# A change to a kernel

A Trainium2 kernel in raw Bass. Each change is traced through the code before it is run; then its result is given, and at the end why.

## The inputs

From the reference program:

~~~python
kernel_name = 'mk_hybrid_d2_jaxref_r8_a5ae06'
~~~

The reference program's inputs, by name, type and shape:

~~~text
L0_attn_a_x: float32 [4, 1024, 128]
L0_attn_a_w_qkv: float32 [128, 384]
L0_attn_a_w_out: float32 [128, 128]
L0_attn_a_b_out: float32 [128]
L0_attn_b_Wq: float32 [128, 128]
L0_attn_b_bq: float32 [128]
L0_attn_b_Wk: float32 [128, 128]
L0_attn_b_bk: float32 [128]
L0_attn_b_Wv: float32 [128, 128]
L0_attn_b_bv: float32 [128]
L0_attn_b_Wo: float32 [128, 128]
L0_attn_b_bo: float32 [128]
L0_attn_b_decay_params: float32 [16, 2]
L0_attn_b_mix_weights: float32 [16, 2]
L0_ffn_router_w: float32 [128, 8]
L0_ffn_w_in: float32 [8, 128, 128]
L0_ffn_b_in: float32 [8, 128]
L0_ffn_w_out: float32 [8, 128, 128]
L0_ffn_b_out: float32 [8, 128]
L1_attn_a_Wqkv: float32 [384, 128]
L1_attn_a_bqkv: float32 [384]
L1_attn_a_Wgate: float32 [128, 128]
L1_attn_a_bgate: float32 [128]
L1_attn_a_Wout: float32 [128, 128]
L1_attn_a_bout: float32 [128]
L1_attn_a_pos_bias: float32 [68, 16]
L1_attn_a_offsets: int32 [68]
L1_attn_b_qw: float32 [128, 128]
L1_attn_b_kw: float32 [128, 128]
L1_attn_b_vw: float32 [128, 128]
L1_attn_b_ow: float32 [128, 128]
L1_ffn_router_w: float32 [128, 8]
L1_ffn_w1: float32 [8, 128, 128]
L1_ffn_w2: float32 [8, 128, 128]
L1_ffn_shared_gate_up: float32 [128, 256]
L1_ffn_shared_down: float32 [128, 128]
L1_ffn_shared_gate_w: float32 [128, 1]
~~~

## The kernel

This version passes the check below. Parts that the changes do not touch are left out, as marked.

~~~python
import concourse.bass as bass
from concourse import mybir
from contextlib import ExitStack
fp32 = mybir.dt.float32
bf16 = mybir.dt.bfloat16
i32 = mybir.dt.int32
ALU = mybir.AluOpType
ACT = mybir.ActivationFunctionType
AX = mybir.AxisListType
B, T, D = 4, 1024, 128
H, HD = 16, 8
E = 8
P = 128
TILES = B * T // P
TPB = T // P
CH = 512
TPC = CH // P
NCH = B * T // CH
G, GH = 4, 4
PARTS = 3
ROWS = PARTS * PARTS * HD
VW = HD + 1
NEG = -1.0e30
SCALE = float(HD) ** -0.5
EPS = 1e-5
LN_D = 32
NOFF = 68
TABX = 1920
ROWX = TABX + 127
class Signal:
    def __init__(self, sem):
        self.sem, self.base = sem, 1
    def __call__(self, n):
        return self.sem, self.base + n
    def close(self, total):
        self.base += total
def hybrid_program(nc, t, out):
    ctx = ExitStack()
    with ctx:
        used = {}
        def sb(name, shape, dt=fp32, where=ctx):
            used[name] = used.get(name, 0) + 1
            name += f"_{used[name]}" if used[name] > 1 else ""
            return where.enter_context(nc.sbuf_tensor(name, shape, dt))
        def dram(name, shape, dt=fp32):
            return nc.dram_tensor(name, shape, dt, kind="Internal").ap()
        signals = {}
        def sig(name):
            if name not in signals:
                signals[name] = Signal(ctx.enter_context(nc.semaphore(name)))
                nc.sync.sem_inc(signals[name].sem, 1)
            return signals[name]
        x_sb = sb("x_sb", [P, TILES + TPC, D])
        stats = sb("stats", [P, TILES, 6])
# ... lines 55 to 61 left out
        bank = [ctx.enter_context(nc.psum_tensor(f"bank{i}", [P, CH], fp32)) for i in range(8)]
# ... lines 63 to 73 left out
        def at(ap, offset, dims):
            return bass.AP(ap.tensor, offset, dims)
        def prologue():
            W = T + 127
            with ExitStack() as mem:
# ... lines 79 to 111 left out
                LOADS = 10
                cuts = [(a, min(a + CH, W)) for a in range(0, W, CH)]
                @block.sync
                def _(sp):
# ... lines 116 to 133 left out
                def _(pool):
                    nc.gpsimd.memset(three[:], 1.0).then_inc(three_set.sem, 1)
                    nc.gpsimd.memset(V_sb[:], 1.0).then_inc(filled.sem, 1)
                    nc.gpsimd.memset(x_sb[:, TILES:TILES + TPC, :], 0.0).then_inc(filled.sem, 1)
                    nc.gpsimd.memset(meanvar[:, TILES:TILES + TPC, :], 0.0).then_inc(filled.sem, 1)
                    nc.gpsimd.memset(rstd[:, TILES:TILES + TPC], 1.0).then_inc(filled.sem, 1)
                    nc.gpsimd.memset(eps[:], EPS).then_inc(filled.sem, 1)
                @block.vector
                def _(v):
                    done = [0]
                    def step(ins):
                        done[0] += 1
                        ins.then_inc(vstep.sem, 1)
                        v.wait_ge(*vstep(done[0]))
                    v.wait_ge(*loaded(16 * LOADS))
                    step(nc.vector.tensor_scalar(clip[:], clip[:], 0.01, 0.9999, ALU.max, ALU.min))
                    nc.vector.tensor_reduce(mix_nmax[:], mixes[:], AX.X, ALU.max, negate=True).then_inc(clipped.sem, 1)
                    nc.vector.tensor_reduce(pb_nmax[:], pbT[:], AX.X, ALU.max, negate=True).then_inc(biasmax.sem, 1)
# ... lines 152 to 165 left out
                    for r in range(2):
                        for c, (a, b) in enumerate(cuts):
                            k = r * len(cuts) + c
                            v.wait_ge(*sums(k + 1))
                            nc.vector.tensor_copy(count[:, r, a:b], bank[k][0:H, 0:b - a])
# ... lines 171 to 182 left out
                def _(act):
                    act.wait_ge(*clipped(1))
                    nc.scalar.activation(lndp[:], clip[:], ACT.Ln).then_inc(logs.sem, 1)
                    nc.scalar.activation(mix_exp[:], mixes[:], ACT.Exp, bias=mix_nmax[:, 0:1]).then_inc(mixexp.sem, 1)
                    act.wait_ge(*biasmax(1))
                    nc.scalar.activation(pexp[:], pbT[:], ACT.Exp, bias=pb_nmax[:, 0:1]).then_inc(pbexp.sem, 1)
                    act.wait_ge(*logs(1))
                    for n in range(2):
                        nc.scalar.activation(power[:, n, :], dist[:], ACT.Exp, scale=lndp[:, n:n + 1]).then_inc(powers.sem, 1)
                    act.wait_ge(*esum_ready(1))
                    nc.scalar.activation(lse[:], esum[:], ACT.Ln).then_inc(lse_done.sem, 1)
                @block.tensor
                def _(pe):
                    pe.wait_ge(*loaded(16 * LOADS))
                    pe.wait_ge(*pbexp(1))
                    nc.tensor.transpose(bank[7][0:NOFF, 0:H], pexp[:], ident[0:H, 0:H]).then_inc(pexpT.sem, 1)
                    pe.wait_ge(*hot_ready(2))
                    for r in range(2):
                        for c, (a, b) in enumerate(cuts):
                            nc.tensor.matmul(bank[r * len(cuts) + c][0:96, 0:b - a], three[:], hot[:, r, a:b],
                                             start=True, stop=True).then_inc(sums.sem, 1)
        def norm_signals():
            return {n: sig("ln_" + n) for n in ("stats", "aggr", "std", "rstd", "norm", "transposed", "copied")}
        def close_norm(s):
            for n, total in (("stats", TILES // TPC), ("aggr", 1), ("std", 1), ("rstd", 1),
                             ("norm", NCH + 1), ("transposed", NCH + 1), ("copied", NCH + 1)):
                s[n].close(total)
        def vector_statistics(v, s):
            with v.Fori(0, TILES // TPC) as c:
                for k in range(TPC):
                    ins = nc.vector.bn_stats(stats[:, bass.ds(c * TPC + k, 1), :], x_sb[:, bass.ds(c * TPC + k, 1), :])
                ins.then_inc(s["stats"].sem, 1)
            v.wait_ge(*s["stats"](TILES // TPC))
            for n in range(TILES):
                ins = nc.vector.bn_aggr(meanvar[:, n, :], stats[:, n, :])
            ins.then_inc(s["aggr"].sem, 1)
            v.wait_ge(*s["std"](1))
            nc.vector.reciprocal(rstd[:, 0:TILES], rstd[:, 0:TILES]).then_inc(s["rstd"].sem, 1)
            v.wait_ge(*s["rstd"](1))
        def scalar_statistics(act, s):
            act.wait_ge(*s["aggr"](1))
            nc.scalar.activation(rstd[:, 0:TILES], meanvar[:, 0:TILES, 1], ACT.Sqrt,
                                 bias=eps[:, 0:1]).then_inc(s["std"].sem, 1)
        def vector_normalise(v, s, c, slot):
            v.wait_ge(*s["transposed"](c - 1 if not isinstance(c, int) or c > 1 else 0))
            for k in range(TPC):
                tile = c * TPC + k
                ins = nc.vector.tensor_scalar(
                    xn[:, slot, k, :], x_sb[:, tile, :] if isinstance(c, int) else x_sb[:, bass.ds(tile, 1), :],
                    meanvar[:, tile, 0:1] if isinstance(c, int) else meanvar[:, bass.ds(tile, 1), 0],
                    rstd[:, tile:tile + 1] if isinstance(c, int) else rstd[:, bass.ds(tile, 1)],
                    ALU.subtract, ALU.mult)
            ins.then_inc(s["norm"].sem, 1)
        def tensor_transpose(pe, s, c, slot):
            pe.wait_ge(*s["norm"](c + 1))
            pe.wait_ge(*s["copied"](c))
            for k in range(TPC):
                ins = nc.tensor.transpose(bank[0][:, k * P:(k + 1) * P], xn[:, slot, k, :], ident[:])
            ins.then_inc(s["transposed"].sem, 1)
        def project(cfg):
            rope, biased, gated = cfg["rope"], cfg["biased"], cfg["gated"]
            NQ = 4 if rope else 2
            with ExitStack() as mem:
# ... lines 246 to 249 left out
                turn = sb("turn", [P, 4, T], where=mem) if rope else None
                full = sb("full", [P, 2, CH], where=mem)
                direct = sb("direct", [P, 2, CH], where=mem) if rope else None
                partner = sb("partner", [P, 2, CH], where=mem) if rope else None
# ... lines 254 to 264 left out
                def v_slot(b, half, k):
                    flat = V_sb[:, :, :, :, :].rearrange("p b g n c -> p b (g n c)")
                    tile = flat[:, bass.ds(b, 1), :].rearrange("p b (g n h d) -> p b g n h d", g=G, n=TPB, h=GH)
                    return tile[:, 0, :, half * TPC + k, :, 0:HD]
                block = mem.enter_context(nc.Block())
                nloads = 1 + 2 * biased + rope
                @block.sync
                def _(sp):
# ... lines 273 to 278 left out
                    with sp.Fori(0, B) as b:
                        for half in range(2):
                            for n, dst in enumerate((q3_d, k3_d)):
                                sp.wait_ge(*lo_ready(4 * b + 2 * half + n + 1))
                                for g in range(G):
# ... lines 284 to 315 left out
                def _(act):
                    scalar_statistics(act, ln)
                    def copy_transposed(c, slot):
                        act.wait_ge(*ln["transposed"](c + 1))
                        if not isinstance(c, int):
                            act.wait_ge(*(g_made if gated else v_made)(c - 1))
                        nc.scalar.activation(xTc[:, slot, :], bank[0][:], ACT.Copy).then_inc(ln["copied"].sem, 1)
                    act.wait_ge(*loaded(16 * nloads))
                    if biased:
                        act.wait_ge(*scaled(1))
                    copy_transposed(0, 0)
                    with act.Fori(0, B) as b:
                        for half in range(2):
                            c = b * 2 + half
                            copy_transposed(c + 1, 1 - half)
                            for n in range(2):
                                m = 2 * c + n
                                if not rope:
                                    act.wait_ge(*made[n](c + 1))
                                    act.wait_ge(*r_ready(2 * c))
                                    if biased:
                                        ins = nc.scalar.activation(full[:, n, :], bank[1 + n][:], ACT.Identity,
                                                                   bias=(b_q[:, 0:1], b_qk[:, 1:2])[n],
                                                                   scale=(SCALE, 1.0)[n])
                                    else:
                                        ins = nc.scalar.activation(full[:, n, :], bank[1 + n][:], ACT.Copy,
                                                                   scale=(SCALE, 1.0)[n])
                                    ins.then_inc(f_ready.sem, 1)
                                act.wait_ge(*f_ready(m + 1))
                                act.wait_ge(*stored[half](b * (16 * 2 * G)))
                                nc.scalar.activation(split[:, half, n, 0, :], full[:, n, :], ACT.Copy).then_inc(hi_ready.sem, 1)
                            if not biased:
                                act.wait_ge(*v_made(c + 1))
                                for k in range(TPC):
                                    ins = nc.scalar.activation(v_slot(b, half, k),
                                                               bank[5][:, k * P:(k + 1) * P].rearrange("p (g h d) -> p g h d", g=G, h=GH), ACT.Copy)
                                ins.then_inc(v_out.sem, 1)
                            if gated:
                                act.wait_ge(*g_made(c + 1))
                                nc.scalar.activation(gate_sb[0][:, bass.ds(c * CH, CH)], bank[6][:], ACT.Sigmoid,
                                                     bias=b_qk[:, 2:3]).then_inc(g_out.sem, 1)
                @block.vector
                def _(v):
                    v.wait_ge(*loaded(16 * nloads))
                    if biased:
                        nc.vector.tensor_scalar(b_q[:], b_qk[:, 0:1], SCALE, None, ALU.mult).then_inc(scaled.sem, 1)
                    vector_statistics(v, ln)
                    vector_normalise(v, ln, 0, 0)
                    with v.Fori(0, B) as b:
                        for half in range(2):
                            c = b * 2 + half
                            vector_normalise(v, ln, c + 1, 1 - half)
                            if rope:
                                for n in range(2):
                                    v.wait_ge(*f_ready(2 * c))
                                    for i, dst in ((n, direct), (n + 2, partner)):
                                        v.wait_ge(*made[i](c + 1))
                                        ins = nc.vector.tensor_tensor(dst[:, n, :], bank[1 + i][:],
                                                                      turn[:, i, half * CH:(half + 1) * CH], ALU.mult)
                                    ins.then_inc(turned.sem, 1)
                            if biased:
                                v.wait_ge(*v_made(c + 1))
                                for k in range(TPC):
                                    ins = nc.vector.tensor_tensor(v_slot(b, half, k),
                                                                  bank[5][:, k * P:(k + 1) * P].rearrange("p (g h d) -> p g h d", g=G, h=GH),
                                                                  b_v[:, :].rearrange("p (g h d) -> p g h d", g=G, h=GH), ALU.add)
                                ins.then_inc(v_out.sem, 1)
                            for n in range(2):
                                m = 2 * c + n
                                v.wait_ge(*hi_ready(m + 1))
                                nc.vector.tensor_tensor(rest[:, n, 0, :], full[:, n, :], split[:, half, n, 0, :],
                                                        ALU.subtract).then_inc(r_ready.sem, 1)
                                v.wait_ge(*r_ready(m + 1))
                                nc.vector.tensor_copy(split[:, half, n, 1, :], rest[:, n, 0, :]).then_inc(mid_ready.sem, 1)
                                v.wait_ge(*mid_ready(m + 1))
                                nc.vector.tensor_tensor(split[:, half, n, 2, :], rest[:, n, 0, :], split[:, half, n, 1, :],
                                                        ALU.subtract).then_inc(lo_ready.sem, 1)
                if rope:
                    @block.gpsimd
                    def _(pool):
                        with pool.Fori(0, B) as b:
                            for half in range(2):
                                c = b * 2 + half
                                for n in range(2):
                                    pool.wait_ge(*turned(2 * c + n + 1))
                                    pool.wait_ge(*r_ready(2 * c))
                                    nc.gpsimd.tensor_tensor(full[:, n, :], direct[:, n, :], partner[:, n, :],
                                                            ALU.add).then_inc(f_ready.sem, 1)
            close_norm(ln)
            for s, n in ((loaded, 16 * nloads), (scaled, int(biased)), (v_made, NCH), (g_made, NCH * gated),
                         (v_out, NCH), (g_out, NCH * gated), (turned, 2 * NCH * rope), (f_ready, 2 * NCH),
                         (hi_ready, 2 * NCH), (r_ready, 2 * NCH), (mid_ready, 2 * NCH), (lo_ready, 2 * NCH),
                         (stored[0], 16 * 2 * G * B), (stored[1], 16 * 2 * G * B)):
                s.close(n)
            for s in made:
                s.close(NCH)
        def attend(cfg):
            kind = cfg["kind"]
            full = kind == "decay"
            adds = kind == "sparse"
            STEPS = G * B
            def key_tiles(I):
                if full:
                    return list(range(TPB))
                return [0] + [j for j in range(TPC * I, TPC * (I + 1)) if j] + list(range(1, TPC * I))
            units = [(I, j, 0 if full else max(0, P * j - CH * I)) for I in range(T // CH) for j in key_tiles(I)]
            U = len(units)
            chunk_end = [u == U - 1 or units[u + 1][0] != units[u][0] for u in range(U)]
            diagonal = [] if kind != "causal" else [u for u, (I, j, q0) in enumerate(units) if j >= TPC * I]
            parts = [(h, i, m, min(CH, (T if full else P * (i + 1)) - CH * m))
                     for i in range(TPB) for h in range(GH) for m in range(T // CH) if full or P * (i + 1) > CH * m]
            NP = len(parts)
            UM = U - 2
            wide = [CH - q0 for I, j, q0 in units[:UM] for h in range(GH)]
            slot_end, n = [], 0
            for k in range(len(wide)):
                due = sum(wide[:k + 1]) * sum(p[3] for p in parts) / sum(wide)
                while n < NP and sum(p[3] for p in parts[:n + 1]) <= due + 1e-6:
                    n += 1
                slot_end.append(n)
            assert n == NP
            def slot(u, h):
                k = u * GH + h
                return range(slot_end[k - 1] if k else 0, slot_end[k]) if u < UM else range(0)
            MW = TABX if full else T
            with ExitStack() as mem:
                QA = [sb(f"QA{i}", [ROWS + 1, GH, T], bf16, where=mem) for i in range(B)]
                KA = [sb(f"KA{i}", [ROWS + 1, GH, T], bf16, where=mem) for i in range(B)]
                Vt = [sb(f"Vt{i}", [P, TPB, GH * VW], where=mem) for i in range(B)]
                Ex = sb("Ex", [P, 2, GH, CH], where=mem)
                Ov = sb("Ov", [P, T // CH, CH], where=mem)
                mx = sb("mx", [P, GH * TPB, 2], where=mem)
                nmax = sb("nmax", [P, GH * TPB], where=mem)
                nrow = sb("nrow", [GH * TPB, P], bf16, where=mem)
                waste = sb("waste", [P, 2, CH], bf16, where=mem)
                ntab = GH if kind != "causal" else 1
                tab_f = sb("tab_f", [P, 1, MW], where=mem) if kind != "causal" else None
                tab_m = sb("tab_m", [P, ntab, MW], bf16, where=mem)
                tab_e = sb("tab_e", [P, GH, MW], where=mem) if kind != "causal" else None
                pick = sb("pick", [ROWS + 1, P], bf16, where=mem) if full else None
                ready = [sig(f"at_operands{i}") for i in range(B)]
                once = sig("at_constants")
                filled = sig("at_filled")
                tabf, tabm, tabe = sig("at_row_table"), sig("at_max_table"), sig("at_exp_table")
                m_scores, m_taken = sig("at_first_scores"), sig("at_maxima")
                m_seen, d_seen = sig("at_first_scores_seen"), sig("at_diagonal_seen")
                n_ready, n_turned, n_copied, n_stored = (sig("at_negated"), sig("at_negated_turned"),
                                                         sig("at_negated_copied"), sig("at_negated_stored"))
                scores, biased, lowered, exped, masked = (sig("at_scores"), sig("at_scores_biased"),
                                                          sig("at_scores_lowered"), sig("at_exp"), sig("at_masked"))
                summed, o_out, o_stored = sig("at_values_summed"), sig("at_output_copied"), [sig("at_output_stored0"), sig("at_output_stored1")]
                block = mem.enter_context(nc.Block())
                NLOAD = 2 + PARTS
                NONCE = B + (kind == "causal") + full
                S_BANKS, M_BANKS, O_BANK = (0, 1, 2, 3), (4, 5, 6), 7
                def step_of(g, b):
                    return g * B + b
                def over_steps(eng, body):
                    with eng.Fori(0, G - 1) as g:
                        for b in range(B):
                            body(g, b, False)
                    for b in range(B):
                        body(G - 1, b, b == B - 1)
                @block.sync
                def _(sp):
                    def load(g, b):
                        it = step_of(g, b)
                        base = it * (PARTS * LN_D * T)
                        sp.dma_start(QA[b][0:ROWS, :, :], at(q3_d, base, [[0, PARTS], [GH * T, PARTS * HD], [1, GH * T]])).then_inc(ready[b].sem, 16)
                        for r in range(PARTS):
                            sp.dma_start(KA[b][r * PARTS * HD:(r + 1) * PARTS * HD, :, :],
                                         at(k3_d, base + r * (LN_D * T), [[0, PARTS], [GH * T, HD], [1, GH * T]])).then_inc(ready[b].sem, 16)
                        flat = V_sb[:, b, :, :, :].rearrange("p g n c -> p g (n c)")
                        sp.dma_start(Vt[b][:, :, :].rearrange("p n c -> p (n c)"),
                                     flat[:, g, :] if isinstance(g, int) else flat[:, bass.ds(g, 1), :]).then_inc(ready[b].sem, 16)
                    if kind == "causal":
                        sp.dma_start(tab_m[:, 0, :], t["causal"]).then_inc(once.sem, 16)
                    for i in range(B):
                        sp.dma_start(KA[i][ROWS:ROWS + 1, :, :], t["ones"]).then_inc(once.sem, 16)
                    if full:
                        sp.dma_start(pick[:], t["pick"]).then_inc(once.sem, 16)
                    def load_tab_m(g):
                        for h in range(GH):
                            n = g * GH + h
                            sp.wait_ge(*tabm(n))
                            sp.dma_start(tab_f[:, 0, :], at(decay_t if full else biasr_t, n * (P * MW),
                                                            [[MW, P], [1, MW]])).then_inc(tabf.sem, 16)
                    def load_tab_e(g):
                        for h in range(GH):
                            if not isinstance(g, int) or g > 0:
                                sp.wait_ge(*biased(g * (B * U * GH)))
                            sp.dma_start(tab_e[:, h, :], at(decay_t if full else bias_t, (g * GH + h) * (P * MW),
                                                            [[MW, P], [1, MW]])).then_inc(tabe.sem, 16)
                    def store_row(b, it):
                        sp.wait_ge(*n_copied(it + 1))
                        sp.dma_start(QA[b][ROWS:ROWS + 1, :, :], nrow[:]).then_inc(n_stored.sem, 16)
                    load(0, 0)
                    if kind != "causal":
                        sp.wait_ge(*tables_made(16 * 3))
                        load_tab_m(0)
                        load_tab_e(0)
                    load(0, 1)
                    load(0, 2)
                    load(0, 3)
                    store_row(0, 0)
                    def body(g, b, last):
                        it = step_of(g, b)
                        more = not (isinstance(g, int) and g == G - 1)
                        def stores(I):
                            sp.wait_ge(*o_out(it * 2 + I + 1))
                            for h in range(GH):
                                sp.dma_start(at(ol_d, it * (GH * VW * T) + (h * VW * T + I * CH), [[T, VW], [1, CH]]),
                                             Ov[32 * h:32 * h + VW, I, :]).then_inc(o_stored[I].sem, 16)
                        stores(0)
                        if not last:
                            store_row((b + 1) % B, it + 1)
                        if more and b == B - 2 and kind != "causal":
                            load_tab_m(g + 1)
                        stores(1)
                        if more:
                            load(g + 1, b)
                            if b == B - 1 and kind != "causal":
                                load_tab_e(g + 1)
                    over_steps(sp, body)
                    for I in range(2):
                        sp.wait_ge(*o_stored[I](16 * GH * STEPS))
                @block.tensor
                def _(pe):
                    def first_scores(g, b, some):
                        it = step_of(g, b)
                        for n in some:
                            h, i, m, width = parts[n]
                            pe.wait_ge(*m_taken(it * NP + max(0, n - 2)))
                            nc.tensor.matmul(bank[M_BANKS[n % 3]][:, 0:width], QA[b][0:ROWS, h, i * P:(i + 1) * P],
                                             KA[b][0:ROWS, h, m * CH:m * CH + width], start=True,
                                             stop=True).then_inc(m_scores.sem, 1)
                    def turn_maxima(it):
                        pe.wait_ge(*n_ready(it + 1))
                        nc.tensor.transpose(bank[M_BANKS[0]][0:GH * TPB, 0:P], nmax[:], ident[:]).then_inc(n_turned.sem, 1)
                    def values(g, b, u):
                        it = step_of(g, b)
                        I, j, q0 = units[u]
                        pe.wait_ge(*exped((it * U + u + 1) * GH))
                        if u in diagonal:
                            pe.wait_ge(*masked(it * len(diagonal) + diagonal.index(u) + 1))
                        first = u == 0 or chunk_end[u - 1]
                        if first:
                            pe.wait_ge(*o_out(it * 2 + I))
                        for h in range(GH):
                            ins = nc.tensor.matmul(bank[O_BANK][32 * h:32 * h + VW, q0:CH],
                                                   Vt[b][:, j, h * VW:(h + 1) * VW], Ex[:, u % 2, h, 0:CH - q0],
                                                   start=first, stop=chunk_end[u])
                        ins.then_inc(summed.sem, 1)
                    def second_scores(g, b, u, h):
                        it = step_of(g, b)
                        I, j, q0 = units[u]
                        n = (it * U + u) * GH + h
                        pe.wait_ge(*exped(n - GH + 1 if b > 0 or u > 0 else n - h))
                        nc.tensor.matmul(bank[S_BANKS[h]][:, 0:CH - q0],
                                         KA[b][0:ROWS + (not full), h, j * P:(j + 1) * P],
                                         QA[b][0:ROWS + (not full), h, I * CH + q0:(I + 1) * CH],
                                         start=True, stop=True).then_inc(scores.sem, 1)
                    def lower_scores(g, b, u, h):
                        it = step_of(g, b)
                        I, j, q0 = units[u]
                        pe.wait_ge(*biased((it * U + u) * GH + h + 1))
                        nc.tensor.matmul(bank[S_BANKS[h]][:, :], pick[:], QA[b][0:ROWS + 1, h, I * CH:(I + 1) * CH],
                                         start=False, stop=True, skip_group_check=True).then_inc(lowered.sem, 1)
                    pe.wait_ge(*once(16 * NONCE))
                    pe.wait_ge(*ready[0](16 * NLOAD))
                    first_scores(0, 0, range(NP))
                    turn_maxima(0)
                    def body(g, b, last):
                        it = step_of(g, b)
                        nb = (b + 1) % B
                        ng = g + 1 if nb == 0 else g
                        pe.wait_ge(*n_stored(16 * (it + 1)))
                        pe.wait_ge(*filled(1))
                        if not last:
                            pe.wait_ge(*ready[nb]((ng + 1) * (16 * NLOAD)))
                        for u in range(U):
                            for h in range(GH):
                                second_scores(g, b, u, h)
                                if not last:
                                    first_scores(ng, nb, slot(u, h))
                                if full and h > 0:
                                    lower_scores(g, b, u, h - 1)
                            if full:
                                lower_scores(g, b, u, GH - 1)
                            if u > 0:
                                values(g, b, u - 1)
                            if not last and u == UM:
                                turn_maxima(it + 1)
                        values(g, b, U - 1)
                    over_steps(pe, body)
                @block.scalar
                def _(act):
                    def copy_row(it):
                        act.wait_ge(*n_turned(it + 1))
                        if not (isinstance(it, int) and it == 0):
                            act.wait_ge(*n_stored(16 * it))
                        nc.scalar.activation(nrow[:], bank[M_BANKS[0]][0:GH * TPB, 0:P], ACT.Copy).then_inc(n_copied.sem, 1)
                    copy_row(0)
                    def copy_output(it, I):
                        act.wait_ge(*summed(it * U + max(n for n, x in enumerate(units) if x[0] == I) + 1))
                        if not (isinstance(it, int) and it == 0):
                            act.wait_ge(*o_stored[I](it * (16 * GH)))
                        nc.scalar.activation(Ov[:, I, :], bank[O_BANK][:], ACT.Copy).then_inc(o_out.sem, 1)
                    def body(g, b, last):
                        it = step_of(g, b)
                        for u in range(U):
                            I, j, q0 = units[u]
                            for h in range(GH):
                                n = (it * U + u) * GH + h
                                act.wait_ge(*(scores if kind == "causal" else lowered if full else biased)(n + 1))
                                if h == 0 and b + u > 0:
                                    act.wait_ge(*summed(it * U + u - 1))
                                elif h == 0:
                                    act.wait_ge(*summed(it * U))
                                nc.scalar.activation(Ex[:, u % 2, h, 0:CH - q0], bank[S_BANKS[h]][:, 0:CH - q0],
                                                     ACT.Exp).then_inc(exped.sem, 1)
                            if u > 0 and chunk_end[u - 1]:
                                copy_output(it, 0)
                            if not last and u == UM:
                                copy_row(it + 1)
                        copy_output(it, 1)
                    over_steps(act, body)
                @block.vector
                def _(v):
                    nc.vector.memset(mx[:], NEG * 1e8)
                    nc.vector.memset(bank[O_BANK][:], 0.0).then_inc(filled.sem, 1)
                    v.wait_ge(*filled(1))
                    if kind == "causal":
                        v.wait_ge(*once(16 * NONCE))
                    def convert_tables(g):
                        for h in range(GH):
                            n = g * GH + h
                            v.wait_ge(*tabf(16 * (n + 1)))
                            nc.vector.tensor_copy(tab_m[:, h, :], tab_f[:, 0, :]).then_inc(tabm.sem, 1)
                        v.wait_ge(*tabm(g * GH + GH))
                    def maxima(it, some):
                        for n in some:
                            h, i, m, width = parts[n]
                            if not (isinstance(it, int) and it == 0 and n < 2):
                                v.wait_ge(*m_taken(it * NP + n - 1))
                            v.wait_ge(*m_scores(it * NP + n + 1))
                            v.sem_inc(m_seen.sem, 1)
                            c0 = CH * m + (TPB - 1 - i) * P
                            tab = tab_m[:, h if kind != "causal" else 0, c0:c0 + width]
                            nc.vector.tensor_tensor_reduce(out=waste[:, n % 2, 0:width], in0=bank[M_BANKS[n % 3]][:, 0:width],
                                                           in1=tab, scale=1.0, scalar=NEG * 1e8,
                                                           op0=ALU.mult if full else ALU.add, op1=ALU.max,
                                                           accum_out=mx[:, h * TPB + i, m:m + 1]).then_inc(m_taken.sem, 1)
                    def negate(it):
                        v.wait_ge(*m_taken((it + 1) * NP))
                        if not (isinstance(it, int) and it == 0):
                            v.wait_ge(*n_turned(it))
                        nc.vector.tensor_reduce(nmax[:], mx[:], AX.X, ALU.max, negate=True).then_inc(n_ready.sem, 1)
                    if kind != "causal":
                        convert_tables(0)
                    maxima(0, range(NP))
                    negate(0)
                    def body(g, b, last):
                        it = step_of(g, b)
                        nb = (b + 1) % B
                        if kind != "causal":
                            if b == 0:
                                v.wait_ge(*tabe((g + 1) * (16 * GH)))
                            if nb == 0 and not last:
                                convert_tables(g + 1)
                        for u in range(U):
                            I, j, q0 = units[u]
                            c0 = CH * I + q0 - P * j + (TABX - T if full else 0)
                            for h in range(GH):
                                if kind != "causal":
                                    v.wait_ge(*scores((it * U + u) * GH + h + 1))
                                    s = bank[S_BANKS[h]][:, 0:CH - q0]
                                    nc.vector.tensor_tensor(s, s, tab_e[:, h, c0:c0 + CH - q0],
                                                            ALU.mult if full else ALU.add).then_inc(biased.sem, 1)
                                if not last:
                                    maxima(it + 1, slot(u, h))
                            if not last and u == UM - 1:
                                negate(it + 1)
                    over_steps(v, body)
                if diagonal:
                    @block.gpsimd
                    def _(pool):
                        def body(g, b, last):
                            it = step_of(g, b)
                            for k, u in enumerate(diagonal):
                                pool.wait_ge(*exped((it * U + u + 1) * GH))
                                pool.sem_inc(d_seen.sem, 1)
                                tile = Ex[:, u % 2, :, 0:P]
                                nc.gpsimd.affine_select(out=tile, in_=tile, compare_op=ALU.is_ge, fill=0.0, base=0,
                                                        pattern=[[0, GH], [1, P]], channel_multiplier=-1).then_inc(masked.sem, 1)
                        over_steps(pool, body)
            D8 = len(diagonal)
            other = kind != "causal"
            for s in ready:
                s.close(16 * NLOAD * G)
            for s, n in ((once, 16 * NONCE), (filled, 1), (tabf, 16 * GH * G * other),
                         (tabm, GH * G * other), (tabe, 16 * GH * G * other), (m_scores, NP * STEPS), (m_taken, NP * STEPS),
                         (n_ready, STEPS), (n_turned, STEPS), (n_copied, STEPS), (n_stored, 16 * STEPS),
                         (scores, U * GH * STEPS), (biased, U * GH * STEPS * other), (lowered, U * GH * STEPS * full),
                         (exped, U * GH * STEPS), (masked, D8 * STEPS), (m_seen, NP * STEPS), (d_seen, D8 * STEPS), (summed, U * STEPS), (o_out, 2 * STEPS),
                         (o_stored[0], 16 * GH * STEPS), (o_stored[1], 16 * GH * STEPS)):
                s.close(n)
        def finish_attention(cfg):
            gated, biased = cfg["gated"], cfg["out_biased"]
            with ExitStack() as mem:
# ... lines 726 to 729 left out
                O = sb("O", [P, 2, T], where=mem)
                R = sb("R", [P, 2, T], where=mem)
                N = sb("N", [P, 2, T], where=mem)
# ... lines 733 to 738 left out
                NL = 1 + biased
# ... lines 740 to 781 left out
                    def _(pool):
                        pool.wait_ge(*loaded(16 * NL))
                        for c in range(NCH):
                            dst = x_sb[:, c * TPC:(c + 1) * TPC, :]
                            nc.gpsimd.tensor_tensor(dst, dst, b_o[:, :].unsqueeze(1).to_broadcast([P, TPC, D]),
                                                    ALU.add).then_inc(bias_added.sem, 1)
# ... lines 788 to 805 left out
        def route(cfg, mem_xT, weight):
            shared = cfg["shared"]
            NR = E + shared
            with ExitStack() as mem:
# ... lines 810 to 824 left out
                def _(sp):
                    sp.dma_start(w_r[:], cfg["w_r"]).then_inc(loaded.sem, 16)
                    sp.dma_start(number[:], t["number"].partition_broadcast(P)).then_inc(loaded.sem, 16)
# ... lines 828 to 842 left out
                def _(act):
                    scalar_statistics(act, ln)
                    def copy_transposed(c, slot):
                        act.wait_ge(*ln["transposed"](c + 1))
                        if not isinstance(c, int):
                            act.wait_ge(*made(c - 1))
                            act.wait_ge(*xT_kept(c - 1))
                        nc.scalar.activation(xTc[:, slot, :], bank[0][:], ACT.Copy).then_inc(ln["copied"].sem, 1)
                    copy_transposed(0, 0)
                    with act.Fori(0, NCH // 2) as cc:
# ... lines 853 to 862 left out
                def _(v):
# ... lines 864 to 873 left out
                    v.wait_ge(*loaded(32))
                    done = [0]
                    def chained(ins):
                        done[0] += 1
                        ins.then_inc(step.sem, 1)
                        v.wait_ge(*step(done[0]))
                    wide = [P, TILES, E]
                    countdown = number[:, :].unsqueeze(1).to_broadcast(wide)
# ... lines 882 to 904 left out
                    chained(nc.vector.tensor_tensor(weight[:, :, 0:E], hit[:, 0, :, :],
                                                    total[:, 0, :].unsqueeze(2).to_broadcast(wide), ALU.mult))
                    steps[0] = done[0]
            close_norm(ln)
            for s, n in ((loaded, 32), (made, NCH), (kept, NCH), (xT_kept, NCH), (step, steps[0]), (shift_ready, 1),
# ... lines 910 to 912 left out
        def experts(cfg, xT, weight):
            shared = cfg["shared"]
            NR = E + shared
            NE = E + shared
            act_fn = ACT.Silu if shared else ACT.Gelu_apprx_tanh
            with ExitStack() as mem:
# ... lines 919 to 931 left out
                NL = 2 if shared else 3 + TPC
                ADDS = NE * TPC + (not shared)
                H_BANKS, GATE_BANK, UP_BANK, Y_BANKS, B_BANK = (0, 1), 2, 3, (4, 5), 6
                @block.sync
                def _(sp):
                    sp.dma_start(w_up[:], cfg["w_up"].rearrange("p (e f) -> p e f", f=P)).then_inc(loaded.sem, 16)
                    sp.dma_start(w_down[:], cfg["w_down"].rearrange("p (e f) -> p e f", f=P)).then_inc(loaded.sem, 16)
                    if not shared:
                        sp.dma_start(b_up[:], cfg["b_up"]).then_inc(loaded.sem, 16)
                        sp.wait_ge(*filled(1))
                        for k in range(TPC):
                            sp.dma_start(b_down[k * E:(k + 1) * E, k * P:(k + 1) * P], cfg["b_down"]).then_inc(loaded.sem, 16)
                if not shared:
                    @block.gpsimd
                    def _(pool):
                        nc.gpsimd.memset(b_down[:], 0.0).then_inc(filled.sem, 1)
                        nc.gpsimd.memset(wst[:], 0.0).then_inc(filled.sem, 1)
                        pool.wait_ge(*filled(2))
                        with pool.Fori(0, NCH // 2) as cc:
                            for half in range(2):
                                c = cc * 2 + half
                                pool.wait_ge(*turned(cc * 2))
                                nc.gpsimd.tensor_copy(wst[:, half, 0:TPC * E].rearrange("p (n e) -> p n e", e=E),
                                                      weight[:, bass.ds(c * TPC, TPC), 0:E]).then_inc(staged.sem, 1)
                @block.tensor
                def _(pe):
                    pe.wait_ge(*loaded(16 * NL))
                    def down_products(c, half, e):
                        d = half * NE + e
                        pe.wait_ge(*(active(c * E + e + 1) if e < E else gated(c + 1)))
                        pe.wait_ge(*added_before(c, half, e))
                        for k in range(TPC):
                            ins = nc.tensor.matmul(bank[Y_BANKS[d % 2]][:, k * P:(k + 1) * P],
                                                   h[:, d % 2, k * P:(k + 1) * P], w_down[:, e, :], start=True, stop=True)
                        ins.then_inc(down.sem, 1)
                    def added_before(c, half, e):
                        if e >= 2:
                            return added(c * ADDS + (e - 1) * TPC)
                        return added(c * ADDS if half == 0 else c * ADDS - (not shared) - (1 - e) * TPC)
                    with pe.Fori(0, NCH // 2) as cc:
                        for half in range(2):
                            c = cc * 2 + half
                            moving = xT[:, bass.ds(c * CH, CH)]
                            for e in range(NE):
# ... lines 976 to 984 left out
                                if e > 0:
                                    down_products(c, half, e - 1)
                                if e == 3 and not shared:
                                    pe.wait_ge(*staged(c + 1))
                                    pe.wait_ge(*added(c * ADDS))
                                    nc.tensor.transpose(bank[B_BANK][:, 0:P], wst[:, half, :], ident[:]).then_inc(turned.sem, 1)
                                if e == 6 and not shared:
                                    pe.wait_ge(*wT_ready(c + 1))
                                    nc.tensor.matmul(bank[B_BANK][:], wT[:, half, :], b_down[:], start=True,
# ... lines 994 to 996 left out
                def _(act):
                    act.wait_ge(*loaded(16 * NL))
                    with act.Fori(0, NCH // 2) as cc:
                        for half in range(2):
                            c = cc * 2 + half
                            for e in range(E):
# ... lines 1003 to 1010 left out
                                ins.then_inc(active.sem, 1)
                                if e == 4 and not shared:
                                    act.wait_ge(*turned(c + 1))
                                    act.wait_ge(*bias_made(c))
# ... lines 1015 to 1050 left out
        def epilogue():
            with ExitStack() as mem:
                stored = sig("x_stored")
                block = mem.enter_context(nc.Block())
                @block.sync
                def _(sp):
                    sp.dma_start(out.rearrange("(n p) f -> p n f", p=P), x_sb[:, 0:TILES, :]).then_inc(stored.sem, 16)
                    sp.wait_ge(*stored(16))
        gate_sb = [None]
        def attention(cfg):
            with ExitStack() as mem:
                if cfg["gated"]:
                    gate_sb[0] = sb("gate_sb", [P, B * T], where=mem)
                project(cfg)
                attend(cfg)
                finish_attention(cfg)
        def moe(cfg):
            with ExitStack() as mem:
                xT = sb("xT", [P, B * T], where=mem)
                weight = sb("weight", [P, TILES, E + 1], where=mem)
                route(cfg, xT, weight)
                experts(cfg, xT, weight)
# ... lines 1073 to 1084 left out
        prologue()
        for n, ffn in enumerate((ffn0, ffn0, ffn1, ffn1)):
            attention(attentions[n])
            moe(ffn)
        epilogue()
def kernel(**inputs):
# ... lines 1091 to 1093 left out
    def get(name):
        return np.asarray(inputs[name])
    perm = np.array([(GH * g + h) * HD + d for g in range(G) for d in range(HD) for h in range(GH)])
    swap = np.array([(GH * g + h) * HD + (d ^ 1) for g in range(G) for d in range(HD) for h in range(GH)])
    def side_by_side(*parts):
        return np.ascontiguousarray(np.concatenate(parts, axis=1))
    def column(*rows):
        return np.ascontiguousarray(np.stack(rows, axis=1))
    def experts(w):
        return np.ascontiguousarray(w.transpose(1, 0, 2).reshape(P, -1))
    f32, half_type = np.float32, mybir.dt.np(bf16)
    a = {}
# ... lines 1106 to 1152 left out
    for name, value in a.items():
        value = np.ascontiguousarray(value)
        arrays[f"in_{name}"] = value
        tensors[name] = nc.dram_tensor(f"in_{name}", value.shape, mybir.dt.from_np(value.dtype), kind="ExternalInput").ap()
    out = nc.dram_tensor("out_x", (B * T, D), fp32, kind="ExternalOutput").ap()
    hybrid_program(nc, tensors, out)
    r = run_bass_kernel_spmd(nc, [arrays], core_ids=[0])
    return r.results[0]["out_x"].reshape(B, T, D)
~~~

## The check

Each version is built for the chip and then run in the instruction-level simulator with its race detector on. The run must end, and the outputs must be finite and agree with the reference within bounds. A version can fail by a data race, a semaphore race, a deadlock, NaN or inf, wrong values, a read of memory that it has not written, or a refusal by the build. The simulator fills memory that was never written with NaN and refuses most reads of bytes that still belong to an earlier tile.

## Change 1, to the kernel above

~~~diff
--- before.py
+++ after.py
@@ -437,6 +437,9 @@
             def slot(u, h):
                 k = u * GH + h
                 return range(slot_end[k - 1] if k else 0, slot_end[k]) if u < UM else range(0)
+            def ahead(k):
+                done = slot_end[min(k, len(slot_end) - 1)] if k >= 0 else 0
+                return min(slot_end[min(k + 1, len(slot_end) - 1)], done + 3)
             MW = TABX if full else T
             with ExitStack() as mem:
                 QA = [sb(f"QA{i}", [ROWS + 1, GH, T], bf16, where=mem) for i in range(B)]
@@ -593,19 +596,24 @@
                         pe.wait_ge(*filled(1))
                         if not last:
                             pe.wait_ge(*ready[nb]((ng + 1) * (16 * NLOAD)))
-                        for u in range(U):
-                            for h in range(GH):
-                                second_scores(g, b, u, h)
-                                if not last:
-                                    first_scores(ng, nb, slot(u, h))
-                                if full and h > 0:
-                                    lower_scores(g, b, u, h - 1)
-                            if full:
-                                lower_scores(g, b, u, GH - 1)
-                            if u > 0:
-                                values(g, b, u - 1)
-                            if not last and u == UM:
-                                turn_maxima(it + 1)
+                        slots = [(u, h) for u in range(U) for h in range(GH)]
+                        LAG = 2
+                        if not last:
+                            first_scores(ng, nb, range(ahead(-1)))
+                        for k, (u, h) in enumerate(slots):
+                            second_scores(g, b, u, h)
+                            if not last:
+                                first_scores(ng, nb, range(ahead(k - 1), ahead(k)))
+                            if full and k >= LAG:
+                                lower_scores(g, b, *slots[k - LAG])
+                            if h == GH - 1:
+                                if u > 0:
+                                    values(g, b, u - 1)
+                                if not last and u == UM:
+                                    turn_maxima(it + 1)
+                        if full:
+                            for k in range(len(slots) - LAG, len(slots)):
+                                lower_scores(g, b, *slots[k])
                         values(g, b, U - 1)
                     over_steps(pe, body)
                 @block.scalar
~~~

### Trace

1. The diff, hunk by hunk.
 - Hunk 1 adds `ahead(k)`, a build-time integer function over `slot_end`. It touches no memory.
 - Hunk 2 is in the tensor `body` of `attend`. It flattens (u, h) into `slots`, issues `first_scores` over `range(ahead(-1))` before the first `second_scores`, then over `range(ahead(k-1), ahead(k))`. Banks 4, 5, 6; semaphores `m_taken`, `m_scores`.
 - The same hunk delays `lower_scores` to two slots behind (banks 0 to 3, `biased`, `lowered`) and drains the last two after the loop. `values` and `turn_maxima` move under `h == GH - 1`.

2. Does `ahead` cover each part once? For decay, U = 16, UM = 14, `slot_end` has 56 entries, and NP = 8·4·2 = 64. For the other kinds, U = 4 + 8 = 12 and UM = 10, so there are 40 entries. NP is 4·(4+8) = 48 for causal, and also for sparse.
 - `ahead(k) = min(slot_end[k+1], slot_end[k]+3)` is at least `slot_end[k]`, and `ahead(k-1)` is at most `slot_end[k]`, so the ranges never run backwards.
 - At k = 55 (or 39) both indices clamp to the last entry, giving min(NP, NP+3) = NP. Later k give an empty range.
 - The pieces start at 0 and join end to end, so exactly NP matmuls are issued and `m_scores` still closes at NP·STEPS.

3. Do the early first scores overwrite an untaken bank? `first_scores` waits `m_taken(it * NP + max(0, n - 2))`. Part n uses bank 4 + n % 3, last used by part n-3. Count n-2 covers parts 0 to n-3.
 - For n = 0, 1, 2 the wait is it·NP, meaning all parts of the previous step are taken.
 - Bank 4 also held the transposed maxima of the preceding step, read by `copy_row`. The new call stands after `pe.wait_ge(*n_stored(16 * (it + 1)))`. That store waited `n_copied(it+1)`, which fires when the copy has read bank 4.
 - Within one step, `turn_maxima(it+1)` waits `n_ready(it+2)`, raised after `m_taken((it+2)*NP)`. No PSUM overlap remains.

4. Do the early matmuls have their operands? They read `QA[nb][0:ROWS]` and `KA[nb][0:ROWS]`. The wait on `ready[nb]((ng + 1) * (16 * NLOAD))` precedes them. `store_row` writes only row ROWS = 72, outside their read.

5. Can running ahead lock PE against the Vector engine? After `second_scores` k, PE asks for parts up to `slot_end[k]+2`. The last needs part `slot_end[k]-1` taken.
 - Vector takes that part in its slot k, after waiting `scores` of slot k (decay and sparse), which PE has already issued. The matmuls of parts below `slot_end[k]` came earlier in PE order.
 - The opening call reaches at most n = 2 and needs no Vector progress in this body, so a Vector engine held on `tabe` or in `convert_tables` does no harm.
 - In the middle, `slot_end[k]+3` is exactly the three-bank limit. A fourth part ahead would wait for a part that Vector takes only after the next score, but the cap excludes it. This line closes the cycle.

6. Does `lower_scores` lagging by two lock PE against Scalar? Scalar waits `lowered(n + 1)` before each exp; `second_scores` k waits for the exp of slot k-4.
 - k = 0, 1: no lower is issued; the banks were freed by exps of the preceding step. At b = 0, u = 0 the wait is `n - h`, all earlier steps, whose lowers were drained.
 - k = 4: needs exp of slot 0; lower 0 was issued at k = 2.
 - k = 36 (u = 9, h = 0): needs exp 32, lowered at k = 34. k = 39: needs exp 35, lowered at k = 37.
 - k = 63: needs exp 59, lowered at k = 61. The drain then lowers 62 and 63, before `values(g, b, U - 1)` waits all 64 exps.
 - `lower_scores(k-2)` waits `biased(k-1)` in step-local counting. Vector reaches it after maxima of slots through k-3, already issued. No cycle follows.

7. Can `values` stall, now that two lowers of unit u come after `values(u-1)`? It waits for the exps of unit u-1, whose last lower went out at k = 4u+1, before k = 4u+3.
 - Chunk change: `values(8)` at u = 9 waits `o_out(it*2+1)`. Scalar copies after the exps of u = 8, whose lowers end at k = 37, and waits `summed(it*16+8)`, given by `values(7)` at k = 35. PE reaches k = 39 with both met.
 - Scalar's `exp(u, 0)` waits `summed(it*U+u-1)`, given by `values(u-2)` at slot 4(u-1)+3, so the Ex parity slot is free.

8. Does `turn_maxima` block now that lowers of (14, 2) and (14, 3) follow it? It stands at k = 59 and waits `n_ready`. Vector's `negate` stands after slot 55; its maxima need only parts up to NP, all issued by then, and no `lowered`. Vector slots up to 55 need scores that are issued. PE proceeds, slots 60 and 61 lower the remaining two, and Scalar reaches `copy_row` afterwards. The order closes without a cycle.

9. Is accumulation still right in the score banks? Lower of slot k-2 uses `start=False` in bank (k-2) % 4. The next `start=True` there is slot k+2, later in PE order.
 - The Trainium skill (PSUM) says a start clears bits only over its own bank and quadrants. The interleaved starts are in other banks, so the bits set by slot k-2's score over 512 columns and 128 partitions stay set, and the add lands on the Vector product.
 - The wait on `biased` orders the Vector write before it; Scalar's `lowered` wait orders the read after it. The Trainium skill (TensorE) states that matmuls complete in program order, so each `lowered` count still names its slot.

10. Does a buffer reload overtake a delayed lower? `load(g+1, b)` follows `stores(1)`, which waits `o_out(it*2+2)`, after `summed` of `values(U-1)`. The drained lowers, which read `QA[b]` row 72 as well, precede that matmul in PE order and have completed. `store_row` for step it+1 targets `QA[nb]`, not `QA[b]`.

11. Is `mx` written by the next step before `negate` reads it? Maxima for it+1 wait `m_scores` of a matmul that follows `n_stored(16*(it+1))`, itself behind `n_ready` of step `it`. The early matmuls keep that chain, since they follow the wait.

12. Causal and sparse: `full` is false, so no lower or drain is issued, and `values` falls at the same point after h = 3. Diagonal masking and its waits are untouched. When `last` holds, both first-score calls are skipped. Counters and close totals agree: `scores` stays U·GH per step, and so does `lowered` for decay. The left-out parts of `route`, `experts`, `finish_attention`, `prologue` and `kernel` are unchanged by the diff and not judged.

13. Weighing: no fault was found. The riskiest new access is the run-ahead first score in banks 4 to 6, closed by `done + 3` with the `m_taken` wait, and by `n_stored` for bank 4. The second risk is the delayed lower, closed by its lag of two being under the four-bank reuse distance. The forecast is that the version passes.

Verdict before the run: it passes the check (chance of passing: 93 in 100).

### Result

The version passed the check.

## Why change 1 passed

A near version deadlocked:

~~~text
DeadlockException: Deadlock detected!
simulate(): machine quiescent with 8 timeline(s) still parked — deadlock:
  Core 0: DVE waits for PE, PE waits for DVE.
  The program has branches, so an instruction said to be still to come may never run.
  Core 0: DVE is stuck at I-31790 (TensorTensor, kernel.py:698): at_scores (Sem160) is 1793 and must be >= 1794. PE I-26912 (Matmult, kernel.py:574) would add 1, but comes 2 instructions after I-26904, where PE is stuck; 767 more instructions would add to it.
[cut]
~~~

From that version to this one:

~~~diff
--- before.py
+++ after.py
@@ -438,4 +438,7 @@
                 k = u * GH + h
                 return range(slot_end[k - 1] if k else 0, slot_end[k]) if u < UM else range(0)
+            def ahead(k):
+                done = slot_end[min(k, len(slot_end) - 1)] if k >= 0 else 0
+                return min(slot_end[min(k + 1, len(slot_end) - 1)], done + 3)
             MW = TABX if full else T
             with ExitStack() as mem:
@@ -597,9 +600,9 @@
                         LAG = 2
                         if not last:
-                            first_scores(ng, nb, slot(0, 0))
+                            first_scores(ng, nb, range(ahead(-1)))
                         for k, (u, h) in enumerate(slots):
                             second_scores(g, b, u, h)
-                            if not last and k + 1 < len(slots):
-                                first_scores(ng, nb, slot(*slots[k + 1]))
+                            if not last:
+                                first_scores(ng, nb, range(ahead(k - 1), ahead(k)))
                             if full and k >= LAG:
                                 lower_scores(g, b, *slots[k - LAG])
~~~

The easiest break is a cycle between PE and the Vector engine over three first-score banks. Part n waits `m_taken(it * NP + max(0, n - 2))`, so part n-3 must be taken. Vector takes the parts of slot k only after its wait on score k. The rule comes from the code: before score k+1, PE may ask for at most three parts beyond `slot_end[k]`. The cap `done + 3` in `ahead` enforces it, with `done` 0 for the opening call.

The near version opened with `slot(0, 0)`, uncapped. For the sparse kind the widths give 512 · 18432/14336 = 658 columns due. The parts run 128, 128, 128, 128, 256, so `slot_end[0]` is 4. Part 3 needs part 0 of the same step taken, but Vector first waits for the first score, which follows on PE. `ahead(-1)` is min(4, 3) = 3, and part 3 moves behind that score.

The message fits: `at_scores` stands at 1793, that is base 1 plus 1792 = 1024 + 768, one decay and one 48-score attention finished. DVE wants the next score, and PE is stuck before it. The stuck PE instruction is likely the matmul of part 3. Decay has at most two parts in a slot, and causal Vector waits on no `scores` count.

On a chip. No chip run of this version is shown, and a pass in the simulator leaves that open.

The trace in hindsight. The forecast was right. Step 5 decided it: the last part asked for after score k is `slot_end[k]+2`, it needs `slot_end[k]-1`, and Vector takes that one in slot k. It also handled the opening call, "at most n = 2", which is where the near version stopped. Recounted: 56 and 40 slots, NP 64 and 48, lowers issued two slots later, exps needed four slots back. The pass settles, for the simulator, the doubts over the delayed `lower_scores`, the chunk change and `turn_maxima`. Step 12 set aside the left-out parts, which the diff does not touch; nothing rested on a guess.

To carry over. When a producer is moved ahead of the instruction its consumer waits on, compute how many items each uneven slot holds, the opening slot included, for every configuration, and compare that with the number of buffers; here four parts against three PSUM banks.
